# A change to a kernel

A Trainium2 kernel in raw Bass. Each change is traced through the code before it is run; then its result is given, and at the end why.

## The inputs

From the reference program:

~~~python
kernel_name = 'mk_xattn_ffn_d2_seqx_r8_4cc5ed'
~~~

The reference program's inputs, by name, type and shape:

~~~text
x: float32 [32, 128, 128]
ctx_1024: float32 [32, 128, 128]
mask_BxSxS2_ik1: int32 [32, 128, 128]
L0_xattn_Wq: float32 [128, 128]
L0_xattn_Wk: float32 [128, 128]
L0_xattn_Wv: float32 [128, 128]
L0_xattn_Wo: float32 [128, 128]
L0_ffn_W1: float32 [512, 128]
L0_ffn_b1: float32 [512]
L0_ffn_W2: float32 [128, 512]
L0_ffn_b2: float32 [128]
L1_xattn_Wq: float32 [128, 128]
L1_xattn_bq: float32 [128]
L1_xattn_Wk: float32 [32, 128]
L1_xattn_bk: float32 [32]
L1_xattn_Wv: float32 [32, 128]
L1_xattn_bv: float32 [32]
L1_xattn_Wo: float32 [128, 128]
L1_xattn_bo: float32 [128]
L1_xattn_ln_g: float32 [128]
L1_xattn_ln_b: float32 [128]
L1_ffn_wg_red: float32 [16, 128]
L1_ffn_wg: float32 [8, 16]
L1_ffn_w1: float32 [8, 128, 512]
L1_ffn_b1: float32 [8, 512]
L1_ffn_w2: float32 [8, 512, 128]
L1_ffn_b2: float32 [8, 128]
~~~

## The kernel

This version passes the check below. Parts that the changes do not touch are left out, as marked.

~~~python
from contextlib import ExitStack
import numpy as np
import concourse.bass as bass
from concourse import mybir
ALU = mybir.AluOpType
ACT = mybir.ActivationFunctionType
AX = mybir.AxisListType
F32 = mybir.dt.float32
BF16 = mybir.dt.bfloat16
F16 = mybir.dt.float16
I32 = mybir.dt.int32
B, S, D = 32, 128, 128
HEADS, DK = 16, 8
KV1 = 4
FF = 512
FC = FF // 128
EXPERTS, GATE = 8, 16
# ... lines 18 to 20 left out
PAIRS = B // 2
BODY = 6
AHEAD = 8
START = -4
EARLY = 6
NB = (B - AHEAD) // BODY
# ... lines 27 to 29 left out
STRIDE = 8
MAXROW = SLOTS
TILE = 64
# ... lines 33 to 38 stand in the diff
RW = 2 * D + 4
SCORE_AT, TOKEN_AT = 2 * D, 2 * D + 1
TOKENS = B * S
# ... lines 42 to 45 left out
BIG_ROUND = 12582912.0
def build(nc, a, out):
    ctx = ExitStack()
    with ctx:
        def sb(name, shape, dt=F32):
            return ctx.enter_context(nc.sbuf_tensor(name, shape, dt))
        sems = {}
        def sem(name):
            if name not in sems:
                sems[name] = ctx.enter_context(nc.semaphore(name))
            return sems[name]
        def count(value):
            return max(value, 0) if isinstance(value, int) else value
        SCORE = ctx.enter_context(nc.psum_tensor("score", [128, 2, 512], F32))
        SCORET = ctx.enter_context(nc.psum_tensor("scoreT", [128, 2, 512], F32))
        bank = [SCORE[:, 0, :], SCORE[:, 1, :], SCORET[:, 0, :], SCORET[:, 1, :]]
        bank += [ctx.enter_context(nc.psum_tensor(f"bank{i}", [128, 512], F32)) for i in range(4, 8)]
# ... lines 63 to 68 left out
        XR = sb("XR", [128, B, RW])
        X = XR[:, :, D:2 * D]
        eye = sb("eye", [128, 128])
# ... lines 72 to 89 left out
        WG = sb("WG", [128, GATE])
        wgr = sb("wgr", [EXPERTS, GATE])
        M1 = sb("M1", [128, EXPERTS, FF])
        M2 = sb("M2", [128, EXPERTS, FC, 128])
        M2b = sb("M2b", [96, EXPERTS, 128])
        rank = sb("rank", [128, EXPERTS])
# ... lines 96 to 108 stand in the diff
        rest = [sb(f"rest{i}", [128, PAIR]) for i in range(2)]
        piece = [sb(f"piece{i}", [128, 3, PAIR], BF16) for i in range(2)]
        Qs = [sb(f"Qs{i}", [128, HEADS // 2, PAIR], BF16) for i in range(3)]
# ... lines 112 to 132 left out
        qred = sb("qred", [128, 2])
        qgam = sb("qgam", [128, 2])
# ... lines 135 to 155 left out
        wgs = sb("wgs", [EXPERTS, 2, GATE])
# ... lines 157 to 169 left out
        first = sb("first", [128, 3, EXPERTS + 1])
        blank = sb("blank", [128, EXPERTS, RW])
        zero = blank[:, 0, 0:2 * D]
# ... lines 173 to 179 left out
        before = sb("before", [128, 128], BF16)
# ... lines 181 to 205 left out
        X_CHUNKS = 4
        FIRST_LOADED, LOADED, EXPERTS_LOADED = 16 * len(first_loads), 16 * len(other_loads), 16 * len(expert_loads)
# ... lines 208 to 210 left out
        def run(step, t):
            body["i"] = t // BODY
            step(t, t % BODY)
# ... lines 214 to 220 stand in the diff
                body["i"] = i
# ... lines 222 to 228 stand in the diff
            with eng.Fori(1, (PAIRS - EARLY) // 2) as i:
                for b in range(2):
                    step(i * 2 + b, b)
            for p in range(PAIRS - EARLY, PAIRS):
                step(p, p % 2)
        def is_batch(t):
            return not isinstance(t, int) or 0 <= t < B
        def is_pair(p):
            return not isinstance(p, int) or 0 <= p < PAIRS
        def pair(k):
            return body["i"] * (BODY // 2) + k // 2
# ... lines 240 to 256 left out
        def _(sp):
            def load_x_chunk(c):
                w = B // X_CHUNKS
                sp.dma_start(X[:, c * w:(c + 1) * w, :], xd[:, c * w:(c + 1) * w, :]).then_inc(sem(f"x_loaded{c}"), 16)
# ... lines 261 to 263 left out
            def attention(L):
# ... lines 265 to 303 left out
                def step(t, j):
                    if j % 2 == 0:
                        stack_q(j + 4)
                    else:
                        stack_k(j + 3)
                        load_ctx(j + 7)
                        if L:
                            load_adj(j + 5)
                    max_rows(t + 1, j + 1)
# ... lines 313 to 318 left out
                        sp.dma_start(dst, src).then_inc(sem("weights_loaded"), 16)
# ... lines 320 to 327 left out
            sp.dma_start(rows_d[0:DUMMIES * 128, 0:2 * D].rearrange("(n p) w -> p n w", p=128),
                         zero.unsqueeze(1).broadcast_to([128, DUMMIES, 2 * D])).then_inc(sem("rows_blank"), 16)
            sp.dma_start(rows_d[0:DUMMIES * 128, 2 * D:RW], a["tails"][0:DUMMIES * 128]).then_inc(sem("rows_blank"), 16)
# ... lines 331 to 335 left out
            for e in range(EXPERTS):
                row = sp.value_load(ends[0:1, e:e + 1], min_val=0, max_val=(EXPERTS + 1) * REGION - 128)
                sp.dma_start(rows_d[bass.ds(row, 128), :], blank[:, e, :]).then_inc(sem("rows_blank"), 16)
            def first_row(j):
                return sp.value_load(base[0:1, bass.ds(j, 1)], min_val=0, max_val=(EXPERTS + 1) * REGION - 128)
            def load_xn(j, r, row):
                sp.wait_ge(sem("b_transposed"), count(j - TURNS + 1))
                sp.dma_start(XA[r], rows_d[bass.ds(row, 128), 0:D]).then_inc(sem(f"xa_loaded{r}"), 16)
            def load_x(j, r, row):
                sp.wait_ge(sem("b_y_ready"), count(j - TURNS + 1))
                sp.wait_ge(sem("b_numbered"), count(j - TURNS + 1))
                sp.dma_start(XB[r], rows_d[bass.ds(row, 128), D:RW]).then_inc(sem(f"xb_loaded{r}"), 16)
# ... lines 348 to 352 left out
            def step(j, r, turn):
                if body["entered"]:
                    rows[(r + 1) % TURNS], rows[(r + 2) % TURNS] = first_row(j + 1), first_row(j + 2)
                    body["entered"] = False
                if not isinstance(j, int) or j + TURNS < BLOCKS:
                    rows[r] = first_row(j + TURNS)
                    load_xn(j + TURNS, r, rows[r])
                if not isinstance(j, int) or 0 <= j + 1 < BLOCKS:
                    load_x(j + 1, (r + 1) % TURNS, rows[(r + 1) % TURNS])
            block_loop(sp, step, -TURNS, BLOCKS)
        @block.tensor
# ... lines 364 to 376 stand in the diff
                m = n_kv * DK
                NORM = (2, 4)[L]
                WQ, WK, WV, WO = ((W0[:, 0, :], W0[:, 2, :], W0[:, 4, :], W0[:, 5, :]) if L == 0 else
                                  (W1Q[:], W1K[:], W1V[:], W1O[:]))
                def xn_transposes(k, t):
                    p = pair(k)
                    if is_pair(p):
                        pe.wait_ge(sem("xn_ready"), 2 * (p + P0) + 2)
# ... lines 385 to 440 left out
                    pe.wait_ge(sem("maxima"), count(2 * (t + T0) + half))
# ... lines 442 to 480 left out
                def pv(t, half, k):
# ... lines 482 to 487 left out
                    for r in range(2):
                        c = half * 2 + r
                        for i in range(HQ):
                            at = (packed_head(c, i) if L == 0 else c) * VCOL - r * HALF
# ... lines 492 to 533 left out
                def step(t, j):
                    scores(t + 2, 0, j + 2)
                    pv(t - 1, 1, j - 1)
                    scoresT(t, 0, j)
                    max_transpose(t + 1)
                    out_transpose(t - 2)
                    project(j, 0)
                    regroup(t - 1, j - 1)
                    project(j, 1)
                    scoresT(t, 1, j)
                    scores(t + 2, 1, j + 2)
                    pv(t, 0, j)
                    out_project(t - 2)
                    if j % 2 == 0:
                        project_v(j + 4, t)
                    else:
                        xn_transposes(j + 7, t)
                return step
            def ffn(early):
# ... lines 553 to 569 left out
                def down(p, b):
                    pe.wait_ge(sem("f_relu"), FC * (p + 1))
                    for h in range(2):
                        pe.wait_ge(sem("f_added"), count(2 * p + h - 1))
                        for c in range(FC):
                            mm = nc.tensor.matmul(bank[(4, 7)[h]][:, 0:128], hT[:, b, c, h * S:(h + 1) * S], F2[:, c, :],
                                                  start=(c == 0), stop=(c == FC - 1))
                        mm.then_inc(sem("f_down"), 1)
                def step(p, b):
                    transposes(p + 2, b)
                    up(p + 1, 1 - b)
                    down(p, b)
                    run_early(early, p)
# ... lines 583 to 588 stand in the diff
            def gate():
                G = B // 4
                def transposes(g):
# ... lines 592 to 594 left out
                    for h in range(4):
                        mm = nc.tensor.transpose(bank[g % 2][:, h * S:(h + 1) * S], XR[:, 4 * g + h, 0:D], eye[:])
# ... lines 597 to 636 left out
                nc.tensor.matmul(bank[6][:, 0:EXPERTS], onesb[:], sums[:, G - 1, :], start=True, stop=True).then_inc(sem("counted"), 1)
            def experts():
                def step(j, r, turn):
                    n1, n2 = (r + 1) % TURNS, (r + 2) % TURNS
                    if not isinstance(j, int) or j + 2 < BLOCKS:
                        pe.wait_ge(sem(f"xa_loaded{n2}"), 16 * (turn + (r + 2) // TURNS))
                        pe.wait_ge(sem("b_xT_ready"), count(j + 2))
                        nc.tensor.transpose(bank[0][:, 0:128], XA[n2], eye[:]).then_inc(sem("b_transposed"), 1)
# ... lines 645 to 652 left out
                    if not isinstance(j, int) or 0 <= j < BLOCKS:
# ... lines 654 to 658 left out
                        for c in range(FC):
                            mm = nc.tensor.matmul(bank[4 + r][:, 0:D], bhT[r][:, c * 128:(c + 1) * 128],
                                                  M2[:, bass.ds(e, 1), c:c + 1, :].rearrange("p o c n -> p (o c n)"),
                                                  start=False, stop=(c == FC - 1))
                        mm.then_inc(sem("b_down"), 1)
                pe.wait_ge(sem("biases_cut"), 1)
                block_loop(pe, step, -2, BLOCKS)
            step = attention(0)
# ... lines 667 to 676 stand in the diff
        @block.scalar
        def _(act):
            act.wait_ge(sem("ones_set"), 1)
            nc.scalar.activation(warm[:], ones[:, 0:1], ACT.Exp).then_inc(sem("warm"), 1)
            def attention(L):
                T0, P0 = L * B, L * PAIRS
                def evac_xnT(k):
                    p = pair(k)
                    if is_pair(p):
# ... lines 686 to 715 left out
                def exps(t, half):
                    if is_batch(t):
                        act.wait_ge(sem("scoresT_ready"), 2 * (t + T0) + half + 1)
                        act.wait_ge(sem("pv_done"), count(2 * (t + T0) + half - 1))
                        nc.scalar.activation(P32[:, half * 2:half * 2 + 2, :], SCORET[:], ACT.Exp, scale=SCALE).then_inc(sem("exp_done"), 1)
# ... lines 721 to 725 left out
                def evac_max(t, k):
                    if is_batch(t):
# ... lines 728 to 730 left out
                        act.wait_ge(sem(f"max_rows{L}{k % 2}"), count(16 * pair(k)))
                        nc.scalar.copy(negpT[k % 2][:], MAXT).then_inc(sem("negmaxT_ready"), 1)
                def evac_out(t):
                    if is_batch(t):
# ... lines 735 to 738 left out
                        else:
                            nc.scalar.activation(oT[:], OUTT, ACT.Identity, bias=cols[:, 3:4], scale=cols[:, 2:3]
                                                 ).then_inc(sem("outT_ready"), 1)
# ... lines 742 to 752 stand in the diff
                    exps(t, 0)
                    evac_max(t + 1, j + 1)
                    evac_out(t - 2)
                    if j % 2 == 0:
                        high(j + 4, 1)
                    else:
                        high(j + 5, 0)
                    exps(t, 1)
                    if L:
                        if j % 2 == 0:
                            whole(j + 6, 0)
                        else:
                            whole(j + 5, 1)
                    if L == 0 and j % 2 == 0:
                        values(j + 4)
                    if j % 2 == 0:
                        normalise(j + 8)
                    else:
                        evac_xnT(j + 7)
                return step
            def ffn(early):
                def evac_xnT(p, b):
                    if is_pair(p):
                        act.wait_ge(sem("f_transposed"), p + 1)
                        act.wait_ge(sem("f_up"), count(2 * (p - 1)))
                        nc.scalar.copy(fxnT[:, b, :], bank[b][:, 0:PAIR]).then_inc(sem("f_xnT_ready"), 1)
                def relus(p, b):
                    if is_pair(p):
                        for c in range(FC):
                            act.wait_ge(sem("f_up"), 2 * p + c // 2 + 1)
                            act.wait_ge(sem("f_down"), count(2 * (p - 1)))
                            nc.scalar.activation(hT[:, b, c, :], bank[2 + c // 2][:, c % 2 * PAIR:(c % 2 + 1) * PAIR], ACT.Relu,
                                                 bias=F1b[:, c:c + 1]).then_inc(sem("f_relu"), 1)
                def step(p, b):
                    evac_xnT(p + 2, b)
                    relus(p + 1, 1 - b)
                    run_early(early, p)
                evac_xnT(0, 0)
                evac_xnT(1, 1)
                relus(0, 0)
                pair_loop(act, step)
            def gate():
# ... lines 795 to 801 left out
                for g in range(G + 4):
# ... lines 803 to 812 left out
                    if 1 <= g <= G:
                        act.wait_ge(sem("m_reduced"), g)
                        act.wait_ge(sem("m_logits"), count(g - 2))
                        nc.scalar.copy(xrT[(g - 1) % 2][:], bank[2 + (g - 1) % 2][0:GATE, :]).then_inc(sem("m_reduced_read"), 1)
            def experts():
                def step(j, r, turn):
                    n1, n2 = (r + 1) % TURNS, (r + 2) % TURNS
                    if not isinstance(j, int) or j + 2 < BLOCKS:
                        act.wait_ge(sem("b_transposed"), count(j + 3))
                        nc.scalar.copy(bxT[n2], bank[0][:, 0:128]).then_inc(sem("b_xT_ready"), 1)
                    if not isinstance(j, int) or 0 <= j + 1 < BLOCKS:
                        act.wait_ge(sem("b_up"), count(j + 2))
                        for c in range(FC):
                            ins = nc.scalar.activation(bhT[n1][:, c * 128:(c + 1) * 128], bank[1 + n1][:, c * 128:(c + 1) * 128],
                                                       ACT.Gelu, bias=b1e[n1][:, c:c + 1])
                        ins.then_inc(sem("b_gelu"), 1)
# ... lines 829 to 833 left out
            act.wait_ge(sem("weights_loaded"), LOADED)
            body_loop(act, step, START)
            early = attention(1)
# ... lines 837 to 841 left out
        def _(pool):
            nc.gpsimd.memset(powers[:, 0:4], -0.5).then_inc(sem("powers_set"), 1)
            nc.gpsimd.memset(powers[:, 4:5], 0.5).then_inc(sem("powers_set"), 1)
            nc.gpsimd.memset(powers[:, 5:9], LN_EPS).then_inc(sem("powers_set"), 1)
# ... lines 846 to 851 left out
            def rstd_of(name, index, n, mv_, rs_, depth=1):
                pool.wait_ge(sem(name + "_stats"), count(2 * n * (index + 1)))
                pool.wait_ge(sem(name), count(n * (index + 1 - depth)))
# ... lines 855 to 860 stand in the diff
                    p = pair(k)
                    if is_pair(p):
                        nm = "qk"[which]
                        pool.wait_ge(sem(f"{nm}_rotated"), 2 * p + 2)
                        pool.wait_ge(sem(f"{nm}_pieces"), count(3 * (p + P0)))
                        nc.gpsimd.tensor_tensor(full[which][:], rotA[which][:], rotB[which][:], ALU.add).then_inc(sem(f"{nm}_full"), 1)
                def cut(k, which):
                    p = pair(k)
                    if is_pair(p):
# ... lines 870 to 873 left out
                        nc.gpsimd.tensor_tensor(pc[0:m, 1, :], f, h, ALU.subtract).then_inc(sem(f"{nm}_pieces"), 1)
                        nc.gpsimd.tensor_tensor(r, f, h, ALU.subtract).then_inc(sem(f"{nm}_pieces"), 1)
                        pool.wait_ge(sem(f"{nm}_pieces"), 3 * (p + P0) + 2)
                        nc.gpsimd.tensor_tensor(pc[0:m, 2, :], r, pc[0:m, 1, :], ALU.subtract).then_inc(sem(f"{nm}_pieces"), 1)
                def split_max(t, k):
                    if is_batch(t):
                        nm = negmax[:, k % 2]
                        pool.wait_ge(sem("maxima"), 2 * (t + T0) + 2)
                        pool.wait_ge(sem("negmax_transposed"), count(t + T0))
                        nc.gpsimd.tensor_tensor(negp[:, :, 0, :], nm, zero[:, 0:HEADS].rearrange("p (r h) -> p r h", r=2), ALU.add).then_inc(sem("negmax_split"), 1)
                        pool.wait_ge(sem("negmax_split"), 4 * (t + T0) + 1)
                        nc.gpsimd.tensor_tensor(negrest[:], nm, negp[:, :, 0, :], ALU.subtract).then_inc(sem("negmax_split"), 1)
                        nc.gpsimd.tensor_tensor(negp[:, :, 1, :], nm, negp[:, :, 0, :], ALU.subtract).then_inc(sem("negmax_split"), 1)
                        pool.wait_ge(sem("negmax_split"), 4 * (t + T0) + 3)
                        nc.gpsimd.tensor_tensor(negp[:, :, 2, :], negrest[:], negp[:, :, 1, :], ALU.subtract).then_inc(sem("negmax_split"), 1)
                def out_rstd(t):
                    if is_batch(t):
                        pool.wait_ge(sem("out_norm1"), 4 * t + 4)
                        pool.wait_ge(sem("out_centred"), count(t))
# ... lines 893 to 903 stand in the diff
                        pool.wait_ge(sem("xn_ready"), 2 * (p + P0) + 2)
                        x = X[:, 2 * p:2 * p + 2, :] if isinstance(p, int) else X[:, bass.ds(p * 2, 2), :]
                        nc.gpsimd.tensor_tensor(x, x, rowsb[:, 1:2, :].broadcast_to([128, 2, 128]), ALU.add).then_inc(sem("x_biased"), 1)
                def step(t, j):
                    split_max(t + 1, j + 1)
                    k, which = (j + 4, 1) if j % 2 == 0 else (j + 5, 0)
# ... lines 910 to 932 stand in the diff
                    rstd_of("f_xn_ready", p, 2, fmv[:, b], frstd[:, b], 2)
            def ffn_bias(p):
                if is_pair(p):
                    pool.wait_ge(sem("f_xn_ready"), 2 * p + 2)
                    x = X[:, 2 * p:2 * p + 2, :] if isinstance(p, int) else X[:, bass.ds(p * 2, 2), :]
                    nc.gpsimd.tensor_tensor(x, x, rowsb[:, 2:3, :].broadcast_to([128, 2, 128]), ALU.add).then_inc(sem("f_biased"), 1)
# ... lines 939 to 951 stand in the diff
            pool.wait_ge(sem("m_rstd"), 1)
            nc.gpsimd.tensor_tensor(mrstd[:], mrstd[:], powers[:, 0:1].broadcast_to([128, B]), ALU.pow).then_inc(sem("m_rstd"), 1)
            pool.wait_ge(sem("tokens_numbered"), 1)
            for t in range(B):
# ... lines 956 to 958 left out
                nc.gpsimd.indirect_dma_start(out=rows_d, out_offset=bass.IndirectOffsetOnAxis(ap=sloti[:, t:t + 1], axis=0),
                                             in_=XR[:, t, :], in_offset=None).then_inc(sem("scattered"), 16)
            def step(j, r, turn):
                pool.wait_ge(sem(f"xb_loaded{r}"), 16 * turn)
                pool.wait_ge(sem(f"gone_out{r}"), count(16 * (turn - 1)))
                pool.sem_inc(sem("numbering"), 1)
                nc.gpsimd.tensor_copy(by[r].bitcast(I32)[:, D:D + 1], XB[r].bitcast(I32)[:, TOKEN_AT - D:TOKEN_AT - D + 1]
                                      ).then_inc(sem("b_numbered"), 1)
                pool.wait_ge(sem("b_numbered"), count(j + 1))
                pool.wait_ge(sem("b_y_ready"), count(j + 1))
                pool.sem_inc(sem("going_out"), 1)
                at_ = by[r].bitcast(I32)[:, D:D + 1]
                nc.gpsimd.indirect_dma_start(out=out, out_offset=bass.IndirectOffsetOnAxis(ap=at_, axis=0),
                                             in_=by[r][:, 0:D], in_offset=None).then_inc(sem(f"gone_out{r}"), 16)
# ... lines 973 to 976 left out
        def _(dve):
# ... lines 978 to 980 left out
            nc.vector.memset(first[:], 0.0).then_inc(sem("ones_set"), 1)
# ... lines 982 to 986 left out
            nc.vector.memset(first[0:1, 2, EXPERTS:EXPERTS + 1], -128.0 * B).then_inc(sem("ones_set"), 1)
            dve.wait_ge(sem("ones_set"), 7)
            def norm_stats(name, index, n, src, st_, mv_):
                for i in range(n):
                    nc.vector.bn_stats(st_[:, i, :], src(i)).then_inc(sem(name + "_stats"), 1)
                dve.wait_ge(sem(name + "_stats"), index * 2 * n + n)
                dve.sem_inc(sem("stats_seen"), 1)
                for i in range(n):
                    nc.vector.bn_aggr(mv_[:, i, :], st_[:, i, :]).then_inc(sem(name + "_stats"), 1)
            def norm_apply(name, index, n, src, mv_, rs_, dst):
                dve.wait_ge(sem(name + "_rstd"), count(2 * (index + 1)))
                for i in range(n):
                    nc.vector.tensor_scalar(dst(i), src(i), mv_[:, i, 0:1], rs_[:, i:i + 1], ALU.subtract, ALU.mult
                                            ).then_inc(sem(name), 1)
            def attention(L):
                T0, P0 = L * B, L * PAIRS
                n_kv = (HEADS, KV1)[L]
                NORM = (2, 4)[L]
                def x_of(p):
# ... lines 1006 to 1016 stand in the diff
                        return
                    nm = "qk"[which]
                    dve.wait_ge(sem(f"{nm}_projected"), p + P0 + 1)
                    dve.wait_ge(sem(f"{nm}_full"), count(p + P0))
                    for tab, dst, off in ((cosT, rotA, 0), (sinT, rotB, PAIR)):
                        ins = nc.vector.tensor_tensor(
                            dst[which][:].rearrange("p (b s) -> p b s", b=2),
                            QK[:, off:off + PAIR].rearrange("p (b s) -> p b s", b=2),
                            tab[:].unsqueeze(1).broadcast_to([128, 2, 128]), ALU.mult)
                        ins.then_inc(sem(f"{nm}_rotated"), 1)
                def values(k):
                    p, j = pair(k), k % BODY
                    if is_pair(p):
# ... lines 1030 to 1033 left out
                        bias = rowsb[:, 0, 0:m].rearrange("p (h d) -> p h d", d=DK).unsqueeze(1).broadcast_to([128, 2, n_kv, DK])
                        src = VAL.rearrange("p (b n) -> p b n", b=2)[:, :, 0:m].rearrange("p b (h d) -> p b h d", d=DK)
                        nc.vector.tensor_tensor(v, src, bias, ALU.add).then_inc(sem("v_ready"), 1)
# ... lines 1037 to 1046 left out
                def maxima(t, half, k):
                    if is_batch(t):
                        dve.wait_ge(sem("scores_ready"), 2 * (t + T0) + half + 1)
                        dve.wait_ge(sem("negmax_split"), count(4 * (t + T0) - 4))
                        nc.vector.tensor_reduce(negmax[:, k % 2, :, half * HQ:(half + 1) * HQ],
                                                SCORE[:].rearrange("p r (h k) -> p r h k", h=HQ),
                                                AX.X, ALU.max, negate=True).then_inc(sem("maxima"), 1)
                headed = HEADED.rearrange("p (h e) -> p h e", e=HALF)
                def denominators(t):
                    if is_batch(t):
                        dve.wait_ge(sem("headed"), t + T0 + 1)
                        nc.vector.reciprocal(rden[:], headed[:, :, DK:VW].rearrange("p h o -> p (h o)")).then_inc(sem(f"out_norm{L}"), 1)
                def norm_out(t):
                    if is_batch(t):
# ... lines 1061 to 1063 left out
                        nc.vector.tensor_tensor(onorm[:].rearrange("p (h d) -> p h d", d=DK), headed[:, :, 0:DK],
                                                rden[:].unsqueeze(2).broadcast_to([128, HEADS, DK]), ALU.mult).then_inc(sem(f"out_norm{L}"), 1)
                def out_stats(t):
                    if is_batch(t):
                        dve.wait_ge(sem(f"out_norm{L}"), NORM * t + 2)
                        nc.vector.bn_stats(ostat[:], onorm[:]).then_inc(sem(f"out_norm{L}"), 1)
                        dve.wait_ge(sem(f"out_norm{L}"), NORM * t + 3)
                        dve.sem_inc(sem("stats_seen"), 1)
                        nc.vector.bn_aggr(omv[:], ostat[:]).then_inc(sem(f"out_norm{L}"), 1)
# ... lines 1073 to 1080 left out
                def add_out(t, k):
                    if is_batch(t):
# ... lines 1083 to 1085 left out
                        x = X[:, t, :] if isinstance(t, int) else X[:, bass.ds(t, 1), :].rearrange("p o d -> p (o d)")
                        nc.vector.tensor_tensor(x, x, OUTP, ALU.add).then_inc(sem("attn_added"), 1)
                def tile_stats(t):
                    if is_batch(t):
                        dve.wait_ge(sem("attn_added"), t + T0 + 1)
                        x = X[:, t, :] if isinstance(t, int) else X[:, bass.ds(t, 1), :].rearrange("p o d -> p (o d)")
                        st = mstats[:, t, :] if isinstance(t, int) else mstats[:, bass.ds(t, 1), :].rearrange("p o d -> p (o d)")
                        nc.vector.bn_stats(st, x).then_inc(sem("m_stats"), 1)
# ... lines 1094 to 1102 stand in the diff
                    norm_out(t - 1)
                    if L == 0:
                        if j % 2 == 0:
                            rotate(j + 6, 0)
                        else:
                            rotate(j + 5, 1)
                    else:
                        out_stats(t - 1)
                    maxima(t + 2, 1, j + 2)
                    if L:
                        tile_stats(t - 3)
                        centre_out(t - 1)
                return step
            def ffn(early):
                def x_of(p):
                    if isinstance(p, int):
                        return lambda i: X[:, 2 * p + i, :]
                    return lambda i: X[:, bass.ds(p * 2 + i, 1), :].rearrange("p o d -> p (o d)")
                def stats_of(p, b):
                    if is_pair(p):
                        norm_stats("f_xn_ready", p, 2, x_of(p), fstats[:, b], fmv[:, b])
                def normalise(p, b):
                    if is_pair(p):
                        dve.wait_ge(sem("f_transposed"), count(p - 1))
                        norm_apply("f_xn_ready", p, 2, x_of(p), fmv[:, b], frstd[:, b], lambda i: fxn[:, b, i, :])
                def add(p):
                    dve.wait_ge(sem("f_biased"), p + 1)
                    for h in range(2):
# ... lines 1131 to 1147 stand in the diff
                dve.wait_ge(sem("attn_added"), 2 * B)
                dve.wait_ge(sem("m_stats"), B)
                for t in range(B):
                    nc.vector.bn_aggr(mmv[:, t, :], mstats[:, t, :]).then_inc(sem("m_stats"), 1)
                dve.wait_ge(sem("m_stats"), 2 * B)
                dve.wait_ge(sem("m_rstd"), 2)
                nc.vector.scalar_tensor_tensor(mshift[:], mmv[:, :, 0], -1.0, mrstd[:], ALU.mult, ALU.mult).then_inc(sem("m_shifted"), 1)
                per = [128, 4, EXPERTS]
                ranks = rank[:].unsqueeze(1).broadcast_to(per)
                def choose(g):
                    tiles = slice(4 * g, 4 * g + 4)
                    src = bank[4 + g % 2][:, 0:4 * EXPERTS].rearrange("p (h e) -> p h e", h=4)
                    dve.wait_ge(sem("m_logits"), g + 1)
                    nc.vector.tensor_reduce(top[:, 0, tiles], src, AX.X, ALU.max, negate=True).then_inc(sem("topped"), 1)
# ... lines 1162 to 1165 left out
                    nc.vector.scalar_tensor_tensor(cand[:, tiles, :], lg[:, tiles, :], 0.0, ranks, ALU.is_ge, ALU.mult).then_inc(sem("topped"), 1)
                    dve.wait_ge(sem("topped"), 3 * g + 2)
                    nc.vector.tensor_reduce(top[:, 1, tiles], cand[:, tiles, :], AX.X, ALU.max).then_inc(sem("topped"), 1)
# ... lines 1169 to 1175 left out
                def place_of(g):
                    tiles = slice(4 * g, 4 * g + 4)
                    dve.wait_ge(sem("gate_exp"), g + 1)
                    nc.vector.tensor_reduce(top[:, 2, tiles], ex[:, tiles, :], AX.X, ALU.add).then_inc(sem("gate_summed"), 1)
                    dve.wait_ge(sem("ranked"), g + 1)
                    nc.vector.tensor_tensor(product[:, tiles, :], bank[6 + g % 2][:, 0:4 * EXPERTS].rearrange("p (t e) -> p t e", e=EXPERTS),
                                            chosen[:, tiles, :], ALU.mult).then_inc(sem("ranks_read"), 1)
                    dve.wait_ge(sem("gate_summed"), g + 1)
                    dve.wait_ge(sem("tokens_numbered"), 1)
                    nc.vector.reciprocal(XR[:, tiles, SCORE_AT], top[:, 2, tiles]).then_inc(sem("scored"), 1)
                    dve.wait_ge(sem("ranks_read"), g + 1)
                    nc.vector.tensor_reduce(order[:, tiles], product[:, tiles, :], AX.X, ALU.add).then_inc(sem("ordered"), 1)
# ... lines 1188 to 1217 left out
                nc.vector.scalar_tensor_tensor(first[0:1, 2, 0:EXPERTS], first[0:1, 0, 0:EXPERTS], -128.0, first[0:1, 2, 0:EXPERTS],
                                               ALU.mult, ALU.add).then_inc(sem("placing"), 1)
                nc.vector.tensor_reduce(place[:, 0, :], past[:, 0], AX.X, ALU.add).then_inc(sem("placing"), 1)
                dve.wait_ge(sem("placing"), 8)
                nc.vector.tensor_scalar(expert[:], place[:, 0, :], float(EXPERTS - 1), None, ALU.min).then_inc(sem("placing"), 1)
                nc.vector.tensor_tensor(steps[:], first[0:1, 2, 1:EXPERTS + 1], first[0:1, 2, 0:EXPERTS], ALU.subtract).then_inc(sem("placing"), 1)
                dve.wait_ge(sem("placing"), 10)
                nc.vector.tensor_tensor(past[:, 1], past[:, 0], steps[:].unsqueeze(1).broadcast_to(over), ALU.mult).then_inc(sem("placing"), 1)
                dve.wait_ge(sem("placing"), 11)
                nc.vector.tensor_reduce(place[:, 1, :], past[:, 1], AX.X, ALU.add).then_inc(sem("placing"), 1)
                dve.wait_ge(sem("placing"), 12)
                nc.vector.scalar_tensor_tensor(place[:, 2, :], blk[:], 128.0, place[:, 1, :], ALU.mult, ALU.add).then_inc(sem("placing"), 1)
                dve.wait_ge(sem("placing"), 13)
                nc.vector.tensor_scalar(base[:], place[:, 2, :], float(EXPERTS * REGION), None, ALU.add).then_inc(sem("expert_ready"), 1)
            def experts():
                def step(j, r, turn):
                    n2 = (r + 2) % TURNS
                    if not isinstance(j, int) or 0 <= j + 2 < BLOCKS:
                        e = dve.value_load(expert[0:1, bass.ds(j + 2, 1)], min_val=0, max_val=EXPERTS - 1)
                        nc.vector.tensor_copy(b1e[n2], M1b[:, bass.ds(e, 1), :].rearrange("p o c -> p (o c)")).then_inc(sem("b_bias"), 1)
                        nc.vector.tensor_copy(W1e[n2], M1[:, bass.ds(e, 1), :].rearrange("p o n -> p (o n)")).then_inc(sem("b_picked"), 1)
                    if not isinstance(j, int) or 0 <= j < BLOCKS:
                        dve.wait_ge(sem("b_down"), count(j + 1))
                        dve.wait_ge(sem(f"xb_loaded{r}"), 16 * turn)
                        dve.wait_ge(sem(f"gone_out{r}"), count(16 * (turn - 1)))
                        nc.vector.scalar_tensor_tensor(by[r][:, 0:D], bank[4 + r][:, 0:D], XB[r][:, SCORE_AT - D:SCORE_AT - D + 1],
                                                       XB[r][:, 0:D], ALU.mult, ALU.add).then_inc(sem("b_y_ready"), 1)
# ... lines 1245 to 1251 left out
                nc.vector.tensor_tensor(brest[:], M2b[:], bpieces[:], ALU.subtract).then_inc(sem("bias_cut"), 1)
                dve.wait_ge(sem("bias_cut"), 6)
                nc.vector.tensor_copy(bpieces[32:64], brest[32:64]).then_inc(sem("bias_cut"), 1)
                nc.vector.tensor_copy(bpieces[64:96], brest[64:96]).then_inc(sem("bias_cut"), 1)
                dve.wait_ge(sem("bias_cut"), 8)
                nc.vector.tensor_tensor(brest[64:96], brest[64:96], bpieces[64:96], ALU.subtract).then_inc(sem("bias_cut"), 1)
# ... lines 1258 to 1289 stand in the diff
            dve.wait_ge(sem("gate_unit"), 2)
            dve.wait_ge(sem("gate_norm"), 1)
            nc.vector.tensor_scalar(wgn[:, 2:3], wgn[:, 1:2], 1e-4, None, ALU.max).then_inc(sem("gate_unit"), 1)
            dve.wait_ge(sem("gate_unit"), 3)
# ... lines 1294 to 1304 stand in the diff
def rope_tables():
    inv = (1.0 / np.power(np.float32(10000.0), np.arange(0, DK, 2, dtype=np.float32) / np.float32(DK))).astype(np.float32)
    f = np.outer(np.arange(S, dtype=np.float32), inv).astype(np.float32)
# ... lines 1308 to 1370 left out
~~~

## The check

Each version is built for the chip and then run in the instruction-level simulator with its race detector on. The run must end, and the outputs must be finite and agree with the reference within bounds. A version can fail by a data race, a semaphore race, a deadlock, NaN or inf, wrong values, a read of memory that it has not written, or a refusal by the build. The simulator fills memory that was never written with NaN and refuses most reads of bytes that still belong to an earlier tile. The race detector takes semaphore waits and drains, with what follows from them, as order. Queue order serves between TensorE's matmuls and transposes, except in the row-tile case below; on another engine it does not order a compute instruction's write after an earlier compute instruction's read, whatever the distance. It also counts as data races, when nothing orders them, two engines on one PSUM bank and 32-partition quadrant, reads included; two matmuls from different row tiles of one tiling mode into one bank and quadrant; and two Pool instructions in which different Q7 cores both read or both write the same 16 partitions, the cores being counted from each operand's start partition. A wait on an engine's compute instruction covers its earlier compute instructions. Most reads of SBUF or PSUM bytes last written under another tensor's name are refused, padding included.

## Change 1, to the kernel above

~~~diff
--- before.py
+++ after.py
@@ -33,6 +33,7 @@
 VW = DK + 1
 VCOL = 32
 HALF = VCOL // 2
+GROUPS = ((0, 2), (2, 8), (8, 16), (16, 24), (24, 32))
 SCALE = float(1.0 / np.sqrt(np.float32(DK)))
 MASKED = -float(2.0 ** 100)
 LN_EPS = 1e-5
@@ -96,13 +97,13 @@
         ctxT = [sb(f"ctxT{i}", [128, PAIR]) for i in range(3)]
         adj = [sb(f"adj{i}", [128, 2, 128], I32) for i in range(3)]
         mask = sb("mask", [128, BODY, 128], BF16)
-        stats = sb("stats", [128, 2, 6])
-        mv = sb("mv", [128, 2, 2])
-        rstd = sb("rstd", [128, 2])
+        xst = sb("xst", [128, B, 6])
+        xmv = sb("xmv", [128, B, 2])
+        xrs = sb("xrs", [128, B])
         powers = sb("powers", [128, 9])
         xn = sb("xn", [128, 2, 128])
         xnT = sb("xnT", [128, PAIR])
-        shift = sb("shift", [128, 2])
+        xsh = sb("xsh", [128, B])
         rotA = [sb(f"rotA{i}", [128, PAIR]) for i in range(2)]
         rotB = [sb(f"rotB{i}", [128, PAIR]) for i in range(2)]
         full = [sb(f"full{i}", [128, PAIR]) for i in range(2)]
@@ -214,7 +215,7 @@
         def run_early(step, p):
             if isinstance(p, int) and p >= PAIRS - EARLY:
                 run(step, p - (PAIRS - EARLY) - AHEAD)
-        def body_loop(eng, step, first=-AHEAD):
+        def body_loop(eng, step, first=-AHEAD, before=None):
             for t in range(first, BODY):
                 run(step, t)
             with eng.Fori(1, NB) as i:
@@ -222,7 +223,12 @@
                 for j in range(BODY):
                     step(i * BODY + j, j)
             for t in range(NB * BODY, B + 3):
+                if before and t in before:
+                    before[t]()
                 run(step, t)
+        def every_pair(step):
+            for p in range(PAIRS):
+                step(p, p % 2)
         def pair_loop(eng, step):
             for p in range(2):
                 step(p, p)
@@ -364,13 +370,10 @@
         def _(pe):
             pe.wait_ge(sem("first_loaded"), FIRST_LOADED)
             def quantize_sums():
+                pe.wait_ge(sem("maxima"), 2 * B)
                 for i in range(2):
                     pe.wait_ge(sem("abs_summed"), count(i + 1))
                     nc.tensor.matmul(bank[i][:, 0:1], ones[:], qred[:, i:i + 1], start=True, stop=True).then_inc(sem("abs_total"), 1)
-                pe.wait_ge(sem("gate_unit"), count(5))
-                nc.tensor.transpose(bank[2][0:GATE, 0:EXPERTS], wgs[:, 1, :], eye[0:EXPERTS, 0:EXPERTS]).then_inc(sem("gate_T"), 1)
-                pe.wait_ge(sem("quantized"), 2)
-                pe.wait_ge(sem("gate_unitT"), 1)
             def attention(L):
                 T0, P0 = L * B, L * PAIRS
                 n_kv = (HEADS, KV1)[L]
@@ -583,6 +586,7 @@
                 pe.wait_ge(sem("attn_added"), B)
                 transposes(0, 0)
                 transposes(1, 1)
+                pe.wait_ge(sem("quantized"), 2)
                 up(0, 0)
                 pair_loop(pe, step)
                 pe.wait_ge(sem("f_added"), 2 * PAIRS)
@@ -667,10 +671,12 @@
             for t in range(-AHEAD, START):
                 run(step, t)
             pe.wait_ge(sem("weights_loaded"), LOADED)
-            quantize_sums()
-            body_loop(pe, step, START)
+            body_loop(pe, step, START, {B: quantize_sums})
             early = attention(1)
             ffn(early)
+            pe.wait_ge(sem("gate_unit"), 5)
+            nc.tensor.transpose(bank[2][0:GATE, 0:EXPERTS], wgs[:, 1, :], eye[0:EXPERTS, 0:EXPERTS]).then_inc(sem("gate_T"), 1)
+            pe.wait_ge(sem("gate_unitT"), 1)
             body_loop(pe, early, EARLY - AHEAD)
             gate()
             experts()
@@ -742,11 +748,16 @@
                 def normalise(k):
                     p = pair(k)
                     if is_pair(p):
-                        act.wait_ge(sem("shifted"), 2 * (p + P0) + 2)
+                        if L == 0:
+                            group = next(g for g, (_, end) in enumerate(GROUPS) if 2 * p < end) if isinstance(p, int) else len(GROUPS) - 1
+                            act.wait_ge(sem("shifted0"), 2 * group + 2)
+                        else:
+                            act.wait_ge(sem("shifted1"), p // 2 * 2 + 2 if isinstance(p, int) else p + 2)
                         act.wait_ge(sem("xn_transposed"), count(p + P0))
                         for i in range(2):
                             x = X[:, 2 * p + i, :] if isinstance(p, int) else X[:, bass.ds(p * 2 + i, 1), :].rearrange("p o d -> p (o d)")
-                            nc.scalar.activation(xn[:, i, :], x, ACT.Identity, bias=shift[:, i:i + 1], scale=rstd[:, i:i + 1]
+                            at = slice(2 * p + i, 2 * p + i + 1) if isinstance(p, int) else bass.ds(p * 2 + i, 1)
+                            nc.scalar.activation(xn[:, i, :], x, ACT.Identity, bias=xsh[:, at], scale=xrs[:, at]
                                                  ).then_inc(sem("xn_ready"), 1)
                 def step(t, j):
                     evac_outs(t - 1)
@@ -855,6 +866,21 @@
                 nc.gpsimd.tensor_tensor(rs_, mv_[:, :, 1:2].rearrange("p n o -> p (n o)"), powers[:, 5:5 + n], ALU.add).then_inc(sem(name + "_rstd"), 1)
                 pool.wait_ge(sem(name + "_rstd"), 2 * index + 1)
                 nc.gpsimd.tensor_tensor(rs_, rs_, powers[:, 0:n], ALU.pow).then_inc(sem(name + "_rstd"), 1)
+            def x_shift(name, tiles, n, index):
+                pool.wait_ge(sem(name), 2 * index)
+                nc.gpsimd.tensor_tensor(xrs[:, tiles], xmv[:, tiles, 1], powers[:, 5:6].broadcast_to([128, n]), ALU.add
+                                        ).then_inc(sem(name + "_rstd"), 1)
+                pool.wait_ge(sem(name + "_rstd"), 2 * index + 1)
+                nc.gpsimd.tensor_tensor(xrs[:, tiles], xrs[:, tiles], powers[:, 0:1].broadcast_to([128, n]), ALU.pow
+                                        ).then_inc(sem(name + "_rstd"), 1)
+                pool.wait_ge(sem(name + "_rstd"), 2 * index + 2)
+                nc.gpsimd.tensor_tensor(xsh[:, tiles], xmv[:, tiles, 0], xrs[:, tiles], ALU.mult).then_inc(sem(name), 1)
+                pool.wait_ge(sem(name), 2 * index + 1)
+                nc.gpsimd.tensor_tensor(xsh[:, tiles], zero[:, 0:n], xsh[:, tiles], ALU.subtract).then_inc(sem(name), 1)
+            def x_group(g):
+                lo, end = GROUPS[g]
+                pool.wait_ge(sem("x0_stats"), 2 * end)
+                x_shift("shifted0", slice(lo, end), end - lo, g)
             def attention(L):
                 T0, P0 = L * B, L * PAIRS
                 def whole(k, which):
@@ -893,11 +919,6 @@
                         nc.gpsimd.tensor_tensor(orstd[:], omv[:, 1:2], powers[:, 5:6], ALU.add).then_inc(sem("out_rstd"), 1)
                         pool.wait_ge(sem("out_rstd"), 2 * t + 1)
                         nc.gpsimd.tensor_tensor(orstd[:], orstd[:], powers[:, 0:1], ALU.pow).then_inc(sem("out_rstd"), 1)
-                def shift_of(p):
-                    pool.wait_ge(sem("xn_ready_rstd"), 2 * (p + P0) + 2)
-                    nc.gpsimd.tensor_tensor(shift[:], mv[:, :, 0], rstd[:], ALU.mult).then_inc(sem("shifted"), 1)
-                    pool.wait_ge(sem("shifted"), 2 * (p + P0) + 1)
-                    nc.gpsimd.tensor_tensor(shift[:], zero[:, 0:2], shift[:], ALU.subtract).then_inc(sem("shifted"), 1)
                 def add_bias(k):
                     p = pair(k)
                     if is_pair(p):
@@ -910,23 +931,24 @@
                     if L == 0:
                         whole(k, which)
                     cut(k, which)
-                    if j % 2 == 0 and is_pair(pair(j + 8)):
-                        rstd_of("xn_ready", pair(j + 8) + P0, 2, mv, rstd[:])
-                        shift_of(pair(j + 8))
                     if L and j % 2 == 0:
                         add_bias(j + 6)
                     if L:
                         out_rstd(t - 1)
                 return step
             step = attention(0)
-            run(step, -AHEAD)
+            x_group(0)
             for i in range(3):
                 nc.gpsimd.memset(Qs[i][:], 0.0).then_inc(sem("stacks_cleared"), 1)
-            for t in range(-AHEAD + 1, START):
+            for t in range(-AHEAD, START):
+                if t > -AHEAD:
+                    x_group(t + AHEAD)
                 run(step, t)
+            for g in range(START + AHEAD, len(GROUPS)):
+                x_group(g)
+            body_loop(pool, step, START)
             pool.wait_ge(sem("gate_unit"), 2)
             nc.gpsimd.tensor_tensor(wgn[:, 1:2], wgn[:, 0:1], powers[0:EXPERTS, 4:5], ALU.pow).then_inc(sem("gate_norm"), 1)
-            body_loop(pool, step, START)
             early = attention(1)
             def ffn_rstd(p, b):
                 if is_pair(p):
@@ -939,13 +961,16 @@
             def ffn_step(p, b):
                 ffn_rstd(p + 4, b)
                 ffn_bias(p + 2)
+                if b == 1:
+                    pool.wait_ge(sem("x1_stats"), 4 * p + 4)
+                    x_shift("shifted1", slice(2 * p - 2, 2 * p + 2), 4, p // 2)
                 run_early(early, p)
             pool.wait_ge(sem("weights_loaded"), LOADED)
             for p in range(4):
                 ffn_rstd(p, p % 2)
             ffn_bias(0)
             ffn_bias(1)
-            pair_loop(pool, ffn_step)
+            every_pair(ffn_step)
             body_loop(pool, early, EARLY - AHEAD)
             pool.wait_ge(sem("m_stats"), 2 * B)
             nc.gpsimd.tensor_tensor(mrstd[:], mmv[:, :, 1], powers[:, 5:6].broadcast_to([128, B]), ALU.add).then_inc(sem("m_rstd"), 1)
@@ -1006,11 +1031,6 @@
                     if isinstance(p, int):
                         return lambda i: X[:, 2 * p + i, :]
                     return lambda i: X[:, bass.ds(p * 2 + i, 1), :].rearrange("p o d -> p (o d)")
-                def x_stats(k):
-                    p = pair(k)
-                    if is_pair(p):
-                        dve.wait_ge(sem("xn_ready"), count(2 * (p + P0)))
-                        norm_stats("xn_ready", p + P0, 2, x_of(p), stats, mv)
                 def rotate(k, which):
                     p = pair(k)
                     if not is_pair(p):
@@ -1094,9 +1114,7 @@
                 def step(t, j):
                     add_out(t - 3, j - 3)
                     maxima(t + 2, 0, j + 2)
-                    if j % 2 == 0:
-                        x_stats(j + 8)
-                    elif L:
+                    if L and j % 2 == 1:
                         values(j + 3)
                         make_mask(j + 3)
                     denominators(t - 1)
@@ -1131,17 +1149,25 @@
                         dve.wait_ge(sem("f_down"), 2 * p + h + 1)
                         x = x_of(p)(h)
                         nc.vector.tensor_tensor(x, x, bank[(4, 7)[h]][:, 0:128], ALU.add).then_inc(sem("f_added"), 1)
+                def x_stats(p):
+                    dve.wait_ge(sem("f_added"), 2 * p + 2)
+                    for t in range(2 * p, 2 * p + 2):
+                        nc.vector.bn_stats(xst[:, t, :], X[:, t, :]).then_inc(sem("x1_stats"), 1)
+                    dve.wait_ge(sem("x1_stats"), 4 * p + 2)
+                    for t in range(2 * p, 2 * p + 2):
+                        nc.vector.bn_aggr(xmv[:, t, :], xst[:, t, :]).then_inc(sem("x1_stats"), 1)
                 def step(p, b):
                     stats_of(p + 4, b)
                     normalise(p + 3, 1 - b)
                     add(p)
+                    x_stats(p)
                     run_early(early, p)
                 dve.wait_ge(sem("attn_added"), B)
                 stats_of(0, 0)
                 for p in range(3):
                     stats_of(p + 1, (p + 1) % 2)
                     normalise(p, p % 2)
-                pair_loop(dve, step)
+                every_pair(step)
                 dve.wait_ge(sem("f_added"), 2 * PAIRS)
             def gate():
                 G = B // 4
@@ -1258,32 +1284,44 @@
                 dve.wait_ge(sem("bias_cut"), 9)
                 nc.vector.tensor_copy(bpieces[64:96], brest[64:96]).then_inc(sem("biases_cut"), 1)
                 block_loop(dve, step, -2, BLOCKS)
+            def x_group(g):
+                lo, end = GROUPS[g]
+                dve.wait_ge(sem(f"x_loaded{lo // (B // X_CHUNKS)}"), 16)
+                for t in range(lo, end):
+                    nc.vector.bn_stats(xst[:, t, :], X[:, t, :]).then_inc(sem("x0_stats"), 1)
+                dve.wait_ge(sem("x0_stats"), lo + end)
+                for t in range(lo, end):
+                    nc.vector.bn_aggr(xmv[:, t, :], xst[:, t, :]).then_inc(sem("x0_stats"), 1)
             step = attention(0)
-            dve.wait_ge(sem("x_loaded0"), 16)
-            run(step, -AHEAD)
+            x_group(0)
             for i in range(3):
                 nc.vector.memset(Ks[i][:], 1.0).then_inc(sem("stacks_cleared"), 1)
             dve.wait_ge(sem("first_loaded"), FIRST_LOADED)
-            for t in range(-AHEAD + 1, START):
+            for t in range(-AHEAD, START):
+                if t > -AHEAD:
+                    x_group(t + AHEAD)
                 run(step, t)
-            dve.wait_ge(sem("weights_loaded"), LOADED)
+            for g in range(START + AHEAD, len(GROUPS)):
+                x_group(g)
             dve.wait_ge(sem("zeros_set"), 1)
-            for c in range(1, X_CHUNKS):
-                dve.wait_ge(sem(f"x_loaded{c}"), 16)
             FW = (F1[:], F2[:].rearrange("p c n -> p (c n)"))
-            for i, w in enumerate(FW):
-                nc.vector.tensor_reduce(qred[:, i:i + 1], w, AX.X, ALU.add, apply_absolute_value=True).then_inc(sem("abs_summed"), 1)
-            for i, w in enumerate(FW):
-                dve.wait_ge(sem("abs_total"), i + 1)
-                nc.vector.tensor_scalar(qgam[:, i:i + 1], bank[i][:, 0:1], 1.0 / (FF * D), 1e-5, ALU.mult, ALU.add).then_inc(sem(f"quant{i}"), 1)
-                dve.wait_ge(sem(f"quant{i}"), 1)
-                nc.vector.reciprocal(qred[:, i:i + 1], qgam[:, i:i + 1]).then_inc(sem(f"quant{i}"), 1)
-                dve.wait_ge(sem(f"quant{i}"), 2)
-                nc.vector.tensor_scalar(w, w, qred[:, i:i + 1], 1.0, ALU.mult, ALU.min).then_inc(sem(f"quant{i}"), 1)
-                dve.wait_ge(sem(f"quant{i}"), 3)
-                nc.vector.tensor_scalar(w, w, -1.0, BIG_ROUND, ALU.max, ALU.add).then_inc(sem(f"quant{i}"), 1)
-                dve.wait_ge(sem(f"quant{i}"), 4)
-                nc.vector.tensor_scalar(w, w, BIG_ROUND, None, ALU.subtract).then_inc(sem("quantized"), 1)
+            def sum_weights():
+                dve.wait_ge(sem("weights_loaded"), LOADED)
+                for i, w in enumerate(FW):
+                    nc.vector.tensor_reduce(qred[:, i:i + 1], w, AX.X, ALU.add, apply_absolute_value=True).then_inc(sem("abs_summed"), 1)
+            def quantize():
+                for i, w in enumerate(FW):
+                    dve.wait_ge(sem("abs_total"), i + 1)
+                    nc.vector.tensor_scalar(qgam[:, i:i + 1], bank[i][:, 0:1], 1.0 / (FF * D), 1e-5, ALU.mult, ALU.add).then_inc(sem(f"quant{i}"), 1)
+                    dve.wait_ge(sem(f"quant{i}"), 1)
+                    nc.vector.reciprocal(qred[:, i:i + 1], qgam[:, i:i + 1]).then_inc(sem(f"quant{i}"), 1)
+                    dve.wait_ge(sem(f"quant{i}"), 2)
+                    nc.vector.tensor_scalar(w, w, qred[:, i:i + 1], 1.0, ALU.mult, ALU.min).then_inc(sem(f"quant{i}"), 1)
+                    dve.wait_ge(sem(f"quant{i}"), 3)
+                    nc.vector.tensor_scalar(w, w, -1.0, BIG_ROUND, ALU.max, ALU.add).then_inc(sem(f"quant{i}"), 1)
+                    dve.wait_ge(sem(f"quant{i}"), 4)
+                    nc.vector.tensor_scalar(w, w, BIG_ROUND, None, ALU.subtract).then_inc(sem("quantized"), 1)
+            body_loop(dve, step, START, {B - 1: sum_weights, B: quantize})
             nc.vector.tensor_tensor(wgs[:, 0, :], wgr[:], wgr[:], ALU.mult).then_inc(sem("gate_unit"), 1)
             dve.wait_ge(sem("gate_unit"), 1)
             nc.vector.tensor_reduce(wgn[:, 0:1], wgs[:, 0, :], AX.X, ALU.add).then_inc(sem("gate_unit"), 1)
@@ -1294,11 +1332,10 @@
             nc.vector.reciprocal(wgn[:, 0:1], wgn[:, 2:3]).then_inc(sem("gate_unit"), 1)
             dve.wait_ge(sem("gate_unit"), 4)
             nc.vector.tensor_scalar(wgs[:, 1, :], wgr[:], wgn[:, 0:1], None, ALU.mult).then_inc(sem("gate_unit"), 1)
+            early = attention(1)
+            ffn(early)
             dve.wait_ge(sem("gate_T"), 1)
             nc.vector.tensor_copy(wgT[:], bank[2][0:GATE, 0:EXPERTS]).then_inc(sem("gate_unitT"), 1)
-            body_loop(dve, step, START)
-            early = attention(1)
-            ffn(early)
             body_loop(dve, early, EARLY - AHEAD)
             gate()
             experts()
~~~

### Trace

1. The hunks in order, without judgement.
 - `GROUPS` is added: five tile ranges of layer 0.
 - `stats, mv, rstd, shift` become `xst, xmv, xrs, xsh`, one column per batch tile.
 - `body_loop` gains `before`; `every_pair` is an unrolled loop over 16 pairs.
 - PE `quantize_sums` waits `maxima` 2*B, writes banks 0 and 1, and loses the gate transpose.
 - PE ffn waits `quantized` 2 before `up(0, 0)`.
 - The PE driver runs quantize_sums at t=32 and the gate transpose into bank 2 after ffn.
 - ACT `normalise` waits `shifted0` or `shifted1` and reads `xsh`, `xrs`.
 - Pool gets `x_shift` and `x_group`; `shift_of` is removed; ffn_step runs x_shift on odd p; the gate pow moves after layer 0.
 - DVE loses the attention `x_stats`; ffn gets one (`x1_stats`), unrolled; `x_group` (`x0_stats`), `sum_weights`, `quantize` and the gate copy move.

2. Are the layer 0 statistics ordered? DVE waits `f"x_loaded{lo // (B // X_CHUNKS)}"`. With chunks of 8, lo = 0, 2, 8, 16, 24 gives chunks 0, 0, 1, 2, 3, and each range lies inside its chunk. Before group g the count of `x0_stats` is 2*lo; the bn_stats bring it to lo+end, the waited value (2, 10, 24, 40, 56), and the bn_aggr to 2*end (4, 16, 32, 48, 64). Pool waits `2 * end`. The reads of `xmv` are closed by that wait.

3. Does Pool order its own chain? x_shift waits `name_rstd` 2*index+1 between add and pow, 2*index+2 before the multiply, and `name` 2*index+1 before the subtraction. `sem(name)` thus gains exactly 2 per call. Column widths are 2, 6, 8, 8, 8 in layer 0 and 4 in layer 1, within `zero`'s 256 columns. All operands are SBUF, legal for Pool. Closed.

4. ACT in layer 0: p=0 has 0 < 2, group 0, wait 2. p=1 has 2 < 8, group 1, wait 4. p=4 has 8 < 16, group 2, wait 6. A loop value of p waits `2 * 4 + 2` = 10, and five groups give 10. The wait can be met and covers every tile. X itself is covered because DVE waited for each chunk before its stats.

5. Startup cross-waits: DVE and Pool run all five groups before body_loop, and the groups depend only on X loads and on each other. ACT pair 0 runs at t=-8, pair 1 at t=-6, pair 2 at t=-4, each after a group that needs no ACT work. No cycle.

6. Quantisation over banks 0 and 1, which are SCORE. The last layer 0 scores are for t+2=31, so step 29. PE waits `maxima` 64 at t=32, and DVE gives the last maxima at its step 29. DVE issues sum_weights before step 31 and quantize before step 32, while PE reaches quantize_sums before its own step 32. PE step 31 needs only DVE work up to around step 31, so no visible wait closes a cycle. ffn `transposes(0, 0)` and `transposes(1, 1)` then write banks 0 and 1: PE waits `attn_added` B, and the last add_out is on DVE at t=34, after quantize. A wait on an engine's compute instruction covers its earlier compute instructions, so the bank reads are ordered. F1 and F2 are covered by `quantized` 2 before up(0,0).

7. Gate weights: Pool waits `gate_unit` 2 after its layer 0 loop, and DVE produces it after its own. DVE reaches `gate_unit` 5 before ffn. PE writes bank 2 after `f_added` 32, which follows all up and down work there, and signals `gate_T`; DVE copies and signals `gate_unitT`, for which PE waits before body_loop. The early steps end at t=-3, where scoresT does not yet name a batch. Closed.

8. Layer 1 statistics on DVE: add(p) brings `f_added` to 2p+2, waited. `x1_stats` is 4p before, 4p+2 after bn_stats, 4p+4 after bn_aggr. Pool at odd p waits `4 * p + 4` and covers tiles 2p-2 to 2p+1: p=1 gives tiles 0..3, p=7 tiles 12..15, p=15 tiles 28..31 with a wait of 64, which is the total. Does Pool stall DVE? Pool does ffn_rstd(p+4) and ffn_bias(p+2) before this wait, and DVE step p needs rstd of p+3 and the bias of p only. No cycle.
 Rewriting `xst` and `xmv` after layer 0: Pool's old reads precede layer 0's `shifted0`, on which ACT, PE and then `f_down` depend. The rewritten `xrs` and `xsh` follow the layer 0 ACT reads through the same chain. Closed.

9. ACT in layer 1 waits `p // 2 * 2 + 2 if isinstance(p, int) else p + 2` on `shifted1`. The Pool calls are at p = 1, 3, ..., 15: eight calls, indices 0 to 7, two increments each, so the count ends at 16.
 Early: t=-8 is i=-2, j=4, k=12, pair 0, wait 2. t=-6 is pair 1, wait 2. t=-4 is pair 2, wait 4. Unrolled t=0 is pair 4, wait 6; t=4 is pair 6, wait 8. All are available.

10. Are the loop values also met? BODY is 6 and NB = 24 // 6 = 4. `eng.Fori(1, NB)` covers i = 1, 2, 3, since the tail starts at t=24. In the loop normalise(j + 8) runs at j = 0, 2, 4, so p = 3i + 4, 3i + 5, 3i + 6.
 - i=1: p = 7, 8, 9, waits 9, 10, 11.
 - i=2: p = 10, 11, 12, waits 12, 13, 14.
 - i=3: p = 13, 14, 15, waits 15, 16, 17.
 An even p waits exactly what its group gives; an odd p waits one more than its group's p+1, into the next group's first increment. For p=13 that is 15, which the last group reaches. For p=15 it is 17, and there is no further group.

11. Could something else raise `shifted1`? Only x_shift names it in the printed code, through `then_inc(sem(name), 1)` twice; the rstd steps use `shifted1_rstd`. `every_pair` ends at p=15. Is `is_pair` false for a loop value? It returns true for any non-int. The ACT driver's last lines are left out, but normalising pairs 7 to 15 of layer 1 happens only in this loop: the tail's t=24 gives pair 16, which is skipped. So the wait for 17 is reached at i=3, j=4, t=22.

12. Consequence: ACT stops before pair 15's normalisation, `xn_ready` never gets its last two increments, and PE's xn_transposes for pair 15 waits `2 * (p + P0) + 2` = 64 in vain. DVE and Pool then starve in turn. The stop does not depend on timing.

13. Weighing: the orders of the new buffers, banks 0 to 2 and the weights close in steps 2 to 8. The certain fault is the dynamic threshold p + 2 = 17 against a final count of 16 on `shifted1`, met late in layer 1. The forecast is a hang.

Verdict before the run: it deadlocks (chance of passing: 4 in 100).

### Result

The version deadlocked.

~~~text
DeadlockException: Deadlock detected!
simulate(): machine quiescent with 8 timeline(s) still parked — deadlock:
  The program has branches, so an instruction said to be still to come may never run.
  Core 0: ACT is stuck at I-7587 (EventSemaphore, just before kernel.py:760): shifted1 (Sem216) is 16 and must be >= 17. Everything found on this core that adds to it has run; PL I-8718 (TensorTensor, kernel.py:879) is the last in program order.
  Core 0: PE is stuck at I-4513 (EventSemaphore, just before kernel.py:508): outs_ready (Sem168) is 54 and must be >= 55. ACT I-7296 (TensorCopy, kernel.py:731) adds 1 on each pass of its loop, and ACT is stuck in that loop at I-7587; 14 more instructions would add to it.
  Core 0: DVE is stuck at I-11138 (Reciprocal, kernel.py:1078): headed (Sem170) is 54 and must be >= 55. PE I-3994 (Matmult, kernel.py:508) adds 1 on each pass of its loop, and PE is stuck in that loop at I-4513; 14 more instructions would add to it.
  Core 0: PL is stuck at I-9157 (TensorTensor, kernel.py:900): q_high (Sem214) is 30 and must be >= 31. ACT I-7415 (TensorCopy, kernel.py:711) adds 1 on each pass of its loop, and ACT is stuck in that loop at I-7587; 3 more instructions would add to it.
  Core 0: SP is stuck at I-656 (DMACopy, kernel.py:308): negmaxT_ready (Sem119) is 56 and must be >= 57. ACT I-7317 (TensorCopy, kernel.py:738) adds 1 on each pass of its loop, and ACT is stuck in that loop at I-7587; 12 more i
~~~

## Trying a fix

Steps 10 and 11 of the trace found it. The message's ACT wait, `shifted1` at 16 against 17, is pair 15's `p + 2` in the last loop pass. The parked PE, DVE, Pool and SP waits follow from ACT's stop; SP's line is cut after `12 more i`.

~~~diff
--- before.py
+++ after.py
@@ -753,5 +753,5 @@
                             act.wait_ge(sem("shifted0"), 2 * group + 2)
                         else:
-                            act.wait_ge(sem("shifted1"), p // 2 * 2 + 2 if isinstance(p, int) else p + 2)
+                            act.wait_ge(sem("shifted1"), p // 2 * 2 + 2 if isinstance(p, int) else PAIRS)
                         act.wait_ge(sem("xn_transposed"), count(p + P0))
                         for i in range(2):
~~~

Eight layer 1 groups give 16, which is `PAIRS`, so every loop pair has its whole group covered and no count is unreachable. ACT enters this loop only after its ffn work, and Pool's last `x_shift` needs nothing from the loop, so the stricter wait closes no cycle. Early and unrolled pairs keep their exact waits. The remaining risk is a race or a wrong value that the stop hid in pair 15 or in the gate and expert stages. Chance of passing: 88 in 100.

The patched version passed the check.

The passed run confirms that `PAIRS`, 16, is reachable and that pair 15 hid no further fault; the patched version was not run on a chip. The patch cures the fault. Its wait names all eight groups even for pair 7, which is more order than pairs 7 to 13 need; it can still be met, because Pool calls the last `x_shift` before its own `body_loop`. That ACT enters the loop after its ffn work rests on left-out driver lines.

## Why change 1 failed

The deciding rule is counting in the code: a wait above the final total never passes. Before the change, `shift_of` ran once for each pair with two increments, and `normalise` waited `2 * (p + P0) + 2`, exactly that pair's total, for integer and loop values alike. Grouping two pairs broke that match. A chip running the failing program would hang too (not run).

The trace in hindsight. Steps 9 to 11 decided it, and their counts hold. Step 12 is right that ACT's stop starves the other engines, but false on where PE stops. PE never reaches the wait of `xn_transposes` for pair 15: the message has it parked on `outs_ready`, a count that ACT's output copies raise and that stands still once ACT stops at t=22. Step 5 is false where it says that the groups depend only on X loads and on each other. At t=-6 DVE runs `rotate(j + 6, 0)` for pair 0, which waits `q_projected` and so needs ACT's and PE's work, and groups 3 and 4 come after it in DVE's program order. No cycle follows, because ACT's pairs 0 to 3 need only groups 0 and 1. Step 11 noted that ACT's last driver lines are left out; the message confirms that ACT stands in the loop with no adder left. The failing run reached layer 1's loop, so it also settles that the startup, quantisation and FFN waits of steps 5 to 8 do not deadlock. The patched version's pass extends that to the gate and expert stages, and shows no race in the regrouped buffers.

To carry over. When work signalled once per pair is grouped over two pairs, compute the consumer's dynamic threshold for both parities and for the last index, and compare it with the producer's final count. If the threshold is lowered, check that the count cannot reach it before the writes that the consumer reads are complete.
